# A change to a kernel

A Trainium2 kernel in raw Bass. Each change is traced through the code before it is run; then its result is given, and at the end why.

## The inputs

The reference program's inputs, by name, type and shape:

~~~text
x: float32 [8, 512, 256]
ctx_1024: float32 [8, 1601, 256]
L0_xattn_Wq: float32 [256, 256]
L0_xattn_bq: float32 [256]
L0_xattn_Wk: float32 [256, 256]
L0_xattn_bk: float32 [256]
L0_xattn_Wv: float32 [256, 256]
L0_xattn_bv: float32 [256]
L0_xattn_Wo: float32 [256, 256]
L0_xattn_bo: float32 [256]
L0_ffn_w_gate: float32 [704, 256]
L0_ffn_w_up: float32 [704, 256]
L0_ffn_w_down: float32 [256, 704]
~~~

## The kernel

This version passes the check below. Parts that the changes do not touch are left out, as marked.

~~~python
import concourse.bass as bass
from concourse import mybir
from contextlib import ExitStack
F32 = mybir.dt.float32
BF16 = mybir.dt.bfloat16
I32 = mybir.dt.int32
ALU = mybir.AluOpType
ACT = mybir.ActivationFunctionType
AX = mybir.AxisListType
B, S, E, T, H, D = 8, 512, 256, 1601, 16, 16
I = 704
NC2 = E // 128
QT = S // 128
NKT = 13
# ... lines 15 to 19 left out
HG = 4
NG = H // HG
STEPS = NG * NKT
NB = 16
NF = (I + 127) // 128
FW = [128] * (I // 128) + ([I % 128] if I % 128 else [])
IH = I // 2
# ... lines 27 to 34 left out
K_PARTS = [[0, 0, 1], [0, 1, 2]]
Q_PARTS = [[0, 1, 0], [2, 1, 0]]
HALF = 64
# ... lines 38 to 44 stand in the diff
M_HEADS = QT * FULL + 1
M_GROUP = 2 * M_HEADS
# ... lines 47 to 53 stand in the diff
SLOTS = {
    0: ([("v", 8, "att")], [("ctxT", 0, "early")]),
    1: ([("v", 9, "att")], [("pvT", 3, "late")]),
# ... lines 57 to 64 left out
    10: ([("k", 1, "early")], [("nm", 1, "att")]),
    11: ([("k", 2, "early")], []),
    12: ([("q", 0, "early")], []),
# ... lines 68 to 107 stand in the diff
PRE_SLOTS = {
    5: ([("ctxT", j, "early") for j in range(7)], []),
# ... lines 110 to 119 stand in the diff
    1: ([("pvT", 3, "late")], []), 2: ([("attT", 0, "late")], [("attT", 1, "late")]), 3: ([("o", 0, "late")], []), 4: ([("o", 1, "late")], []),
    5: ([("xqT", 0, "late")], []),
    6: ([("gate", 0, "late"), ("gate", 1, "late")], [("up", 0, "late"), ("up", 1, "late")]),
# ... lines 123 to 131 left out
def slots(kind, n):
    return {"pre": PRE_SLOTS, "tail": TAIL_SLOTS}.get(kind, SLOTS).get(n, ([], []))
PER = {}
for _step in SLOTS.values():
# ... lines 136 to 147 stand in the diff
    1: [("early", "stats", 0)], 2: [("early", "stats", 1)], 3: [("early", "mean", 0)], 5: [("early", "root", 0)], 6: [("early", "apply", 0)], 7: [("early", "apply", 1)],
    12: [("next", "stats", 0), ("next", "stats", 1)], 13: [("next", "mean", 0), ("next", "root", 0)], 14: [("next", "apply", 0), ("next", "apply", 1)],
    47: [("early", "nm", 0)],
}
TAIL_EXTRA = {
    1: DVE_EXTRA[1], 3: [("late", "half", 0)], 4: [("late", "half", 1)], 6: [("late", "hscale", 0)],
    7: [("late", "hpower", 0), ("late", "hscale", 1), ("late", "hpower", 1)], 9: [("late", "hscale", 2), ("late", "hpower", 2)],
# ... lines 155 to 169 stand in the diff
    def __init__(self, kind, i, ahead):
        self.kind, self.i, self.ahead, self.parts = kind, i, ahead, PARTS[kind]
        if kind == "loop" and self.batch("next") < B:
# ... lines 173 to 175 left out
    def count(self, part, per, k):
        return self.batch(part) * per + k
# ... lines 178 to 189 left out
def xattn_ffn(nc, x, ctx_in, wqT, wkT, wvT, woT, bq, bk, bv, bo, w_gate, w_up, w_down, out, scr_k, scr_q):
    es = ExitStack()
    with es:
# ... lines 193 to 196 left out
        def sem(name):
            return es.enter_context(nc.semaphore(name))
        ident = sb("ident", [128, 128])
        wq, wk, wv, wo = (sb(n, [128, NC2, E]) for n in ("wq", "wk", "wv", "wo"))
        one = sb("one", [128, 1])
        bqk, bvc = sb("bqk", [128, 2, NC2]), sb("bvc", [128, NC2])
        bvl, bob = sb("bvl", [128, NC2, 128]), sb("bob", [128, E])
# ... lines 204 to 213 left out
        qstack = sb("qstack", [ROWS, H, S], BF16)
# ... lines 215 to 222 left out
        att = sb("att", [128, QT, E])
# ... lines 224 to 227 left out
        hqT = sb("hqT", [128, NF, 128])
# ... lines 229 to 243 left out
        pvb = ps("pvb", [128, S])
        s_const, s_ones, s_tiny, s_wk, s_w, s_x, s_x1 = (sem(n) for n in ("s_const", "s_ones", "s_tiny", "s_wk", "s_w", "s_x", "s_x1"))
        s_ctx = [sem(f"s_ctx{j}") for j in range(3)]
        s_wraw = [sem("s_wraw0"), sem("s_wraw1")]
        full = {name: sem(f"{name}_full") for name in PER if name != "down0"}
        free = {name: sem(f"{name}_free") for name in PER if name != "down0"}
        st_full, pv_done, pvs_done = (sem(n) for n in ("st_full", "pv_done", "pvs_done"))
# ... lines 251 to 267 stand in the diff
                eng.wait_ge(s, value)
        def iterations(eng, body):
# ... lines 270 to 277 left out
        def job_count(it, job):
            return it.count(job[2], PER[job[0]], job[1] + 1)
# ... lines 280 to 282 left out
        def maxima(it, n):
            part, first, number = ("early", 2 * (n - STEPS + M_LEAD), 2) if n >= STEPS - M_LEAD else ("att", 2 * (n + M_LEAD), 2)
            if it.kind == "first" and n < CATCH_UP:
                first, number = M_GROUP + 3 * n, 3
# ... lines 287 to 308 left out
        def _(sp):
            def x_in(it, part):
                need(sp, full["xnT"], it.count(part, 2, 0))
                if "late" in it.parts:
                    sp.wait_ge(free["gate"], it.count("late", 2 * QT, 2 * QT))
                sp.dma_start(xn[:, :, :], x[it.batch(part), :, :].rearrange("(t p) n -> p t n", p=128)).then_inc(s_x, 16)
            def ctx_in_rows(it, part):
                bi, n1 = it.batch(part), (NKT - 1) * 128
                for n in range(len(CW)):
                    need(sp, k_out[n], it.count(part, 32, 0))
                for piece, (t0, t1) in enumerate(((0, 2), (2, NKT - 1))):
                    sp.dma_start(ctx_rows[:, t0:t1, :], ctx_in[bi, t0 * 128:t1 * 128, :].rearrange("(t p) n -> p t n", p=128)).then_inc(s_ctx[piece], 16)
                sp.dma_start(ctx_rows[0:KROWS[-1], NKT - 1, :], ctx_in[bi, n1:T, :]).then_inc(s_ctx[2], 16)
            def maxima_in(it, g, part):
                sp.wait_ge(nmp_ready, it.count(part, NG, g + 1))
                for a in range(3):
                    sp.dma_start(qstack[MAXROW + a:MAXROW + a + 1, HG * g:HG * (g + 1), :], nmp[:, g % 2, a, :]).then_inc(nm_row[g], 16)
# ... lines 326 to 339 stand in the diff
                need(sp, st_full, it.count("att", HG * STEPS, HG * NKT * (g + 1) if part == "early" else 0))
            def queries_in(it, g, part):
# ... lines 342 to 363 stand in the diff
            def residual_in(it):
                need(sp, s_out, it.count("late", QT * 16, QT * 16))
                sp.dma_start(x1[:, :, :], x[it.batch("att"), :, :].rearrange("(t p) n -> p t n", p=128)).then_inc(s_x1, 16)
            def prologue(it):
                x_in(it, "early")
                ctx_in_rows(it, "early")
                x_in(it, "next")
# ... lines 371 to 378 stand in the diff
                queries_out(it, 1)
                keys_out(it, 1, range(4))
# ... lines 381 to 384 left out
            def body(it):
                has_next, has_early, has_att, has_late = (p in it.parts for p in ("next", "early", "att", "late"))
# ... lines 387 to 393 left out
                if has_early:
                    keys_out(it, 0, range(3))
                    queries_out(it, 0)
# ... lines 397 to 406 stand in the diff
                if has_late:
                    rows_out(it, 0)
                if has_att:
                    maxima_in(it, 3, "att")
                if has_late:
# ... lines 412 to 427 stand in the diff
                if has_early:
                    maxima_in(it, 0, "early")
            iterations(sp, body)
            sp.wait_ge(s_out, B * QT * 16)
        @block.tensor
        def _(pe):
            mm, turn = nc.tensor.matmul, nc.tensor.transpose
# ... lines 435 to 438 left out
            def body(it):
                def shared(job):
# ... lines 441 to 444 left out
                    elif prior is not None:
                        pe.wait_ge(free[prior[0]], 1 + prior[1] if prior[2] == "once" else job_count(it, prior))
                    elif it.kind == "first":
                        before = BANKS.last("pre", 0)
                        pe.wait_ge(free[before[0]], it.count("att", PER[before[0]], before[1] + 1))
# ... lines 450 to 462 left out
                    def c(per, k):
                        return it.count(part, per, k)
# ... lines 465 to 471 left out
                    elif kind == "xnT":
                        if j == 0:
                            pe.wait_ge(xn_ready, c(1, 1))
                        last = rows_T(o, j, xn)
                    elif kind == "q":
                        if it.kind == "pre":
                            pe.wait_ge(s_wk, 6 * 16)
                        if j == 0:
                            pe.wait_ge(free["xnT"], c(2, 2))
                        for h in range(NC2):
                            last = mm(o, wq[:, h, j * 128:(j + 1) * 128], xnT[:, h, :], start=(h == 0), stop=(h == NC2 - 1))
                    elif kind == "k":
# ... lines 484 to 488 left out
                        if j < 4 and it.kind == "pre":
                            pe.wait_ge(free["ctxT"], piece + 1)
                        elif j == 0:
                            pe.wait_ge(free["ctxT"], c(7, 7))
                        for h in range(NC2):
                            last = mm(o[:, 0:w], wk[:, h, m * 128:(m + 1) * 128], ctxT[:, h, COFF[n]:COFF[n] + w], start=(h == 0), stop=(h == NC2 - 1))
                    elif kind == "v":
                        if it.kind == "pre" and j == 0:
                            pe.wait_ge(free["ctxT"], 7)
                            pe.wait_ge(s_w, 5 * 16)
# ... lines 499 to 504 stand in the diff
                    elif kind == "pvT":
                        pe.wait_ge(pvs_done, c(NG, j + 1))
                        for t in range(QT):
                            last = turn(o[:, t * 128:(t + 1) * 128], pvs[:, t * 128:(t + 1) * 128], ident[:, :])
                    elif kind == "attT":
                        pe.wait_ge(att_ready, c(NG, 2 * j + 2))
                        last = rows_T(o, j, att)
                    elif kind == "o":
                        for h in range(NC2):
                            if j == 0:
                                pe.wait_ge(free["attT"], c(2, h + 1))
# ... lines 516 to 528 left out
                    elif kind in ("gate", "up"):
                        t, half = divmod(j, 2)
                        first = (0 if kind == "gate" else I) + half * IH
                        if kind == "gate" and j == 0:
                            pe.wait_ge(free["wT"], 2 * WPIECES)
                        if kind == "gate" and it.kind == "tail" and half == 0:
                            pe.wait_ge(free["xqT"], c(2, t // 2 + 1))
                        elif kind == "gate" and j == 0:
                            pe.wait_ge(free["xqT"], c(2, 2))
                        for h in range(NC2):
                            last = mm(o[:, 0:IH], rowsT[:, h, t * 128:(t + 1) * 128], wguT[:, h, first:first + IH], start=(h == 0), stop=(h == NC2 - 1))
                    elif kind == "hqT":
                        t, half = divmod(j, 2)
                        if half == 0 and it.kind == "tail" and t == QT - 1:
                            pe.wait_ge(hq_tail, 1)
                        elif half == 0:
                            pe.wait_ge(hq_ready, c(QT, t + 1))
# ... lines 546 to 558 stand in the diff
                        raw, rows, _ = raw_piece(p)
                        pe.wait_ge(wq_done, p + 1)
# ... lines 561 to 566 left out
                    last.then_inc(full[kind], 1)
                def scores(n, pair):
                    g, kt = divmod(n, NKT)
                    if it.kind == "first" and n == 0 and pair == 0:
                        for b in range(1, 3):
                            before = BANKS.last("pre", b)
# ... lines 573 to 580 stand in the diff
                    for h in range(2):
                        hd = HG * g + 2 * pair + h
                        if not wide or n == WIDE and pair == 0:
                            need(pe, exp_done[2 * (1 - pair) + h], it.count("att", STEPS, n + pair))
                        elif n > WIDE:
                            pe.wait_ge(exp_done[2 * pair + h], it.count("att", STEPS, n))
                        mm(score_bank(it, n, pair, h)[0:KROWS[kt], :], kstack[:, hd, KOFF[kt]:KOFF[kt] + KROWS[kt]], qstack[:, hd, :], start=True, stop=True).then_inc(st_full, 1)
# ... lines 588 to 595 stand in the diff
                    for t, k0, w, at in tiles:
                        for par in range(2):
# ... lines 598 to 600 left out
                def weighted(n, part):
                    g, kt = divmod(n, NKT)
                    w = KROWS[kt]
# ... lines 604 to 610 stand in the diff
                    for h in range(HG):
                        last = mm(pvb[32 * h:32 * h + D + 1, :], vv[0:w, kt, HG * g + h, :], prob[0:w, n % 2, h, :], start=(kt == 0), stop=(kt == NKT - 1))
                    last.then_inc(pv_done, 1)
                has_att, has_late = "att" in it.parts, "late" in it.parts
                if it.kind == "pre":
                    pe.wait_ge(s_const, 1)
                for n in range(STEPS):
# ... lines 618 to 629 left out
                        weighted(n - 1, "att")
                    elif n == 0 and has_late:
# ... lines 632 to 643 stand in the diff
            copy, activate = nc.scalar.copy, nc.scalar.activation
            for dst, src in ((wk, wkT), (wq, wqT)):
# ... lines 646 to 649 left out
            def weights_in():
# ... lines 651 to 654 left out
                act.dma_start(bob[:, :], bo.rearrange("(o n) -> o n", o=1).broadcast_to([128, E])).then_inc(s_w, 16)
            def raw_in(p):
                dst, rows, _ = raw_piece(p)
# ... lines 658 to 660 left out
                else:
                    act.dma_start(dst, w_down[128 * (p - 4):128 * (p - 3), :]).then_inc(s_wraw[p % 2], 16)
# ... lines 663 to 669 stand in the diff
                        return it.count(part, per, k)
                    act.wait_ge(full[kind], j + 1 if part == "once" else job_count(it, job))
# ... lines 672 to 721 left out
                    elif kind == "hqT":
                        t, half = divmod(j, 2)
# ... lines 724 to 730 left out
                    else:
                        p, half = divmod(j, 2)
                        if p < 4:
                            first = (p // 2) * I + (p % 2) * IH
# ... lines 735 to 742 left out
                    last.then_inc(free[kind], 1)
                    if kind == "wT" and j in (1, 3, 5, 7):
                        raw_in(j // 2 + 2)
                def first_queries():
                    act.wait_ge(q_split, 1)
                    act.dma_start(scr_q[0:128, :, :], qp[:, :, :]).then_inc(q_out, 16)
# ... lines 749 to 759 stand in the diff
                        need(act, pv_done, it.count("att", STEPS, n - 1))
                    for h in range(2):
                        act.wait_ge(st_full, it.count("att", HG * STEPS, HG * n + 2 * pair + h + 1))
                        activate(prob[0:KROWS[kt], n % 2, 2 * pair + h, :], score_bank(it, n, pair, h)[0:KROWS[kt], :], ACT.Exp, scale=SCALE).then_inc(exp_done[2 * pair + h], 1)
                def group_out(g, part):
                    act.wait_ge(pv_done, it.count(part, STEPS, NKT * (g + 1)))
                    if g:
                        act.wait_ge(full["pvT"], it.count(part, NG, g))
                    copy(pvs[:, :], pvb[:, :]).then_inc(pvs_done, 1)
                has_att, has_late = "att" in it.parts, "late" in it.parts
                for n in range(STEPS):
                    if has_att:
                        exps(n, 0)
                    for job in jobs(it, n, 0):
# ... lines 774 to 783 stand in the diff
                        exps(n, 1)
                    for job in jobs(it, n, 1):
# ... lines 786 to 792 left out
        def _(dve):
            v = nc.vector
            v.memset(vv[:, :, :, D:D + 1], 1.0).then_inc(s_ones, 1)
            v.memset(pvb[:, :], 0.0).then_inc(s_ones, 1)
# ... lines 797 to 802 left out
            def body(it):
# ... lines 804 to 809 left out
                def w_linked(ins):
                    made["once"] += 1
                    ins.then_inc(w_link, 1)
                    dve.wait_ge(w_link, made["once"])
                def maximum(job):
# ... lines 815 to 824 left out
                    if j == M_GROUP - 1:
                        dve.wait_ge(max_free, it.count(part, M_BATCH, q + 1))
                        v.tensor_reduce(nmx[:, g % 2, :].rearrange("p (h t) -> p h t", h=HG), cmx[:, g % 2, :, :].rearrange("p h (t n) -> p h t n", t=QT),
# ... lines 828 to 840 stand in the diff
                        v.tensor_tensor(rows, src.rearrange("p (t n) -> p t n", t=2), rows, ALU.add).then_inc(free["o"], 1)
                    elif kind == "gate":
                        t, half = divmod(j, 2)
                        dve.wait_ge(tanh_done, c(2 * QT, j + 1))
                        v.scalar_tensor_tensor(ht[:, t, half * IH:(half + 1) * IH], th[j % 2], 1.0, src[:, 0:IH], op0=ALU.add, op1=ALU.mult).then_inc(free["gate"], 1)
                    elif kind == "up":
                        t, half = divmod(j, 2)
                        dve.wait_ge(free["gate"], c(2 * QT, j + 1))
                        cols = ht[:, t, half * IH:(half + 1) * IH]
                        v.scalar_tensor_tensor(cols, src[:, 0:IH], 0.5, cols, op0=ALU.mult, op1=ALU.mult).then_inc(free["up"], 1)
                    else:
                        v.tensor_tensor(x1[:, j, :], x1[:, j, :], src[:, 0:E], ALU.add).then_inc(free["down"], 1)
                def split_maxima(part, g):
                    def linked(ins, k):
                        ins.then_inc(nm_step, 1)
                        dve.wait_ge(nm_step, it.count(part, 3 * NG, 3 * g + k))
                    dve.wait_ge(free["nm"], it.count(part, NG, g + 1))
# ... lines 858 to 872 left out
                def extra(part, what, k):
                    def c(per, k):
                        return it.count(part, per, k)
# ... lines 876 to 902 left out
                    elif what == "apply":
                        for t in (2 * k, 2 * k + 1):
                            last = v.tensor_scalar(dst[:, t, :], src[:, t, :], mv[:, t, 0:1], rs[:, t:t + 1], ALU.subtract, ALU.mult)
                        if part != "late" and k:
                            last.then_inc(xn_ready, 1)
# ... lines 908 to 910 left out
                        link(v.tensor_reduce(ax[:, :], blocks(xa[:, :]), op=ALU.max, axis=AX.X, apply_absolute_value=True), part)
                    elif what == "xscale":
# ... lines 913 to 918 stand in the diff
                        v.tensor_scalar(mt[:, :], mt[:, :], 1.0, ROUND, ALU.max, ALU.mult).then_inc(xm_ready, 1)
                    elif what == "hround":
# ... lines 921 to 928 left out
                    elif what == "half":
                        two, cols, words = slice(2 * k, 2 * k + 2), slice(32 * k, 32 * (k + 1)), slice(512 * k, 512 * (k + 1))
                        dve.wait_ge(free["o"], c(2, k + 1))
# ... lines 932 to 1010 left out
                for n in range(STEPS):
# ... lines 1012 to 1017 left out
                    for job in todo:
# ... lines 1019 to 1029 stand in the diff
                        if n in W_POWER_AT:
                            weight_powers(W_POWER_AT[n])
# ... lines 1032 to 1037 left out
        def _(pool):
            g_ = nc.gpsimd
            g_.memset(ident[:, :], 0.0).then_inc(c_link, 1)
            g_.memset(one[:, :], 1.0).then_inc(c_link, 1)
            pool.wait_ge(c_link, 2)
# ... lines 1043 to 1054 stand in the diff
                    last = g_.tensor_copy(bvl[:, c, :], bvc[:, c:c + 1].to_broadcast([128, 128]))
                last.then_inc(bvl_ready, 1)
            def body(it):
                def split(whole, parts, step, before, done):
# ... lines 1059 to 1062 left out
                    g_.tensor_tensor(parts[:, 2, :], whole, parts[:, 1, :], ALU.subtract).then_inc(done, 1)
                def work(part, what, k):
                    def c(per, n):
# ... lines 1066 to 1072 stand in the diff
                        split(qx[:, :], qp, q_step, lambda n: c(4, 2 * k + n), q_split)
                    elif what == "k":
                        m, n = divmod(k, 4)
                        w, at = CW[n], COFF[n]
                        if m or it.kind != "pre":
                            pool.wait_ge(free["k"], c(8, k + 1))
                            split(kx[n % 2][:, 0:w], kp[:, :, at:at + w], k_step[m], lambda r: c(8, 2 * n + r), k_split[m])
                    elif what == "xround":
                        m = mt[:, :]
                        pool.wait_ge(xm_ready, c(1, 1))
                        g_.tensor_tensor(xa[:, :], xa[:, :], m, ALU.add).then_inc(xr_step, 1)
# ... lines 1084 to 1089 left out
                    else:
                        y, m = ht[:, k, :], rounding[k] if it.kind == "tail" else mt[:, 0:I]
                        pool.wait_ge(hm_ready, c(QT, k + 1))
                        g_.tensor_tensor(y, y, m, ALU.add).then_inc(h_step, 1)
# ... lines 1094 to 1101 left out
                def weight_rounded(p):
# ... lines 1103 to 1105 left out
                    g_.tensor_tensor(w, w, m, ALU.add).then_inc(w_step, 1)
# ... lines 1107 to 1109 left out
                    g_.tensor_tensor(blocks(w), blocks(w), over(piece_scales(p)[1]), ALU.mult).then_inc(wq_done, 1)
                for n in range(STEPS):
# ... lines 1112 to 1118 stand in the diff
                            weight_scaled(W_SCALE_AT[n])
                        if n in W_POWER_AT:
# ... lines 1121 to 1136 left out
        args.append(nc.dram_tensor(name, a.shape, _mybir.dt.from_np(a.dtype), kind="ExternalInput").ap())
# ... lines 1138 to 1143 left out
~~~

## The check

Each version is built for the chip and then run in the instruction-level simulator with its race detector on. The run must end, and the outputs must be finite and agree with the reference within bounds. A version can fail by a data race, a semaphore race, a deadlock, NaN or inf, wrong values, a read of memory that it has not written, or a refusal by the build. The simulator fills memory that was never written with NaN and refuses most reads of bytes that still belong to an earlier tile. The race detector takes semaphore waits and drains, with what follows from them, as order. Queue order serves between TensorE's matmuls and transposes, except in the row-tile case below; on another engine it does not order a compute instruction's write after an earlier compute instruction's read, whatever the distance. It also counts as data races, when nothing orders them, two engines on one PSUM bank and 32-partition quadrant, reads included; two matmuls from different row tiles of one tiling mode into one bank and quadrant; and two Pool instructions in which different Q7 cores both read or both write the same 16 partitions, the cores being counted from each operand's start partition. A wait on an engine's compute instruction covers its earlier compute instructions. Most reads of SBUF or PSUM bytes last written under another tensor's name are refused, padding included.

## Change 1, to the kernel above

~~~diff
--- before.py
+++ after.py
@@ -38,7 +38,7 @@
 LEAD = 3 * D
 MAXROW = LEAD
 ROWS = HALF + LEAD
-STACK = 12 * 16
+BLOCKS = 6 * 16
 BANK = 512
 FULL = T // BANK
 REST = T - FULL * BANK
@@ -47,7 +47,6 @@
 M_BATCH = NG * M_GROUP
 M_LEAD = 18
 CATCH_UP = 2 * M_LEAD - M_GROUP
-BIAS_AT = STEPS - 7
 WIDE = 35
 SHIFT = {"next": 2, "early": 1, "att": 0, "late": -1}
 PARTS = {"pre": ("early", "next"), "first": ("att", "early", "once", "next"), "loop": ("att", "early", "late"), "last": ("att", "late"), "tail": ("late",)}
@@ -68,40 +67,40 @@
     13: ([("k", 3, "early")], []),
     14: ([("k", 4, "early")], []),
     15: ([("q", 1, "early")], []),
-    16: ([("pvT", 0, "att")], [("xqT", 0, "late")]),
-    17: ([("k", 5, "early")], [("xqT", 1, "late")]),
-    18: ([("k", 6, "early")], []),
-    19: ([("gate", 0, "late")], []),
-    20: ([("gate", 1, "late")], []),
-    21: ([("up", 0, "late")], [("nm", 2, "att")]),
-    22: ([("up", 1, "late"), ("wT", 0, "once")], []),
-    23: ([("gate", 2, "late"), ("wT", 1, "once")], []),
-    24: ([("gate", 3, "late"), ("wT", 2, "once")], []),
-    25: ([("up", 2, "late"), ("wT", 3, "once")], []),
-    26: ([("up", 3, "late")], [("hqT", 0, "late")]),
-    27: ([("gate", 4, "late")], [("hqT", 1, "late")]),
-    28: ([("down0", 0, "late")], []),
-    29: ([("down", 0, "late")], [("pvT", 1, "att")]),
-    30: ([("gate", 5, "late")], []),
-    31: ([("up", 4, "late"), ("wT", 4, "once")], [("hqT", 2, "late")]),
-    32: ([("up", 5, "late"), ("wT", 5, "once")], [("hqT", 3, "late")]),
-    33: ([("gate", 6, "late"), ("wT", 6, "once")], []),
-    34: ([("down0", 1, "late")], []),
-    35: ([("down", 1, "late")], [("nm", 3, "att")]),
-    36: ([("gate", 7, "late"), ("wT", 7, "once")], []),
-    37: ([("up", 6, "late")], [("hqT", 4, "late")]),
-    38: ([("up", 7, "late")], [("hqT", 5, "late")]),
-    39: ([("down0", 2, "late")], []),
-    40: ([("down", 2, "late"), ("wT", 8, "once")], []),
-    41: ([("k", 7, "early")], []),
-    42: ([("v", 0, "early")], [("pvT", 2, "att")]),
-    43: ([("v", 1, "early")], [("hqT", 6, "late"), ("wT", 9, "once")]),
-    44: ([("v", 2, "early")], [("hqT", 7, "late")]),
-    45: ([("down0", 3, "late"), ("wT", 10, "once")], []),
-    46: ([("down", 3, "late"), ("wT", 11, "once")], []),
+    16: ([("k", 5, "early")], []),
+    17: ([("k", 6, "early")], []),
+    18: ([("pvT", 0, "att")], [("xqT", 0, "late")]),
+    19: ([("k", 7, "early")], [("xqT", 1, "late")]),
+    20: ([("gate", 0, "late"), ("bob", 0, "once")], []),
+    21: ([("gate", 1, "late")], [("nm", 2, "att")]),
+    22: ([("up", 0, "late")], []),
+    23: ([("up", 1, "late")], []),
+    24: ([("gate", 2, "late"), ("wT", 0, "once")], []),
+    25: ([("gate", 3, "late"), ("wT", 1, "once")], []),
+    26: ([("up", 2, "late")], []),
+    27: ([("up", 3, "late"), ("wT", 2, "once")], [("hqT", 0, "late")]),
+    28: ([("gate", 4, "late"), ("wT", 3, "once")], [("hqT", 1, "late")]),
+    29: ([("down0", 0, "late")], []),
+    30: ([("down", 0, "late")], []),
+    31: ([("gate", 5, "late")], [("pvT", 1, "att")]),
+    32: ([("up", 4, "late")], [("hqT", 2, "late")]),
+    33: ([("up", 5, "late")], [("hqT", 3, "late")]),
+    34: ([("gate", 6, "late"), ("wT", 4, "once")], [("nm", 3, "att")]),
+    35: ([("down0", 1, "late"), ("wT", 5, "once")], []),
+    36: ([("down", 1, "late")], []),
+    37: ([("gate", 7, "late"), ("wT", 6, "once")], [("hqT", 4, "late")]),
+    38: ([("up", 6, "late"), ("wT", 7, "once")], [("hqT", 5, "late")]),
+    39: ([("up", 7, "late")], []),
+    40: ([("down0", 2, "late")], []),
+    41: ([("down", 2, "late")], [("pvT", 2, "att")]),
+    42: ([("v", 0, "early")], []),
+    43: ([("v", 1, "early")], [("hqT", 6, "late"), ("wT", 8, "once")]),
+    44: ([("v", 2, "early")], [("hqT", 7, "late"), ("wT", 9, "once")]),
+    45: ([("down0", 3, "late")], []),
+    46: ([("down", 3, "late")], []),
     47: ([("v", 3, "early")], [("nm", 0, "early")]),
-    48: ([("v", 4, "early")], []),
-    49: ([("v", 5, "early")], []),
+    48: ([("v", 4, "early")], [("wT", 10, "once")]),
+    49: ([("v", 5, "early")], [("wT", 11, "once")]),
     50: ([("v", 6, "early")], []),
     51: ([("v", 7, "early")], []),
 }
@@ -110,10 +109,8 @@
     8: ([("xnT", j, "early") for j in range(2)], []),
     11: ([("k", j, "early") for j in range(4)], []),
     14: ([("q", 0, "early")], []),
-    35: ([("q", 1, "early")], []),
-    36: ([("k", 4, "early")], []), 37: ([("k", 5, "early")], []), 38: ([("k", 6, "early")], []), 39: ([("k", 7, "early")], []),
-    40: ([("v", 0, "early"), ("v", 1, "early")], []), 42: ([("v", 2, "early"), ("v", 3, "early")], []),
-    44: ([("v", 4, "early"), ("v", 5, "early")], []), 46: ([("v", 6, "early"), ("v", 7, "early")], []),
+    34: ([("q", 1, "early")], []),
+    **{35 + j: ([("k", 4 + j, "early")], []) for j in range(4)}, **{39 + j: ([("v", j, "early")], []) for j in range(8)},
     47: ([("nm", 0, "early")], []),
 }
 TAIL_SLOTS = {
@@ -136,12 +133,12 @@
     for _job in _step[0] + _step[1]:
         PER[_job[0]] = max(PER.get(_job[0], 0), _job[1] + 1)
 DVE_EXTRA = {
-    1: [("late", "norm", 3)], 5: [("late", "stats", 0)], 6: [("late", "stats", 1)], 7: [("late", "mean", 0)],
-    9: [("late", "root", 0)], 10: [("att", "nm", 1), ("late", "apply", 0)], 11: [("late", "apply", 1), ("late", "xmax", 0)],
-    12: [("late", "xscale", 0)], 13: [("late", "xpower", 0)], 15: [("late", "xlast", 0)], 16: [("att", "norm", 0)],
-    21: [("att", "nm", 2)], 22: [("late", "hscale", 0)], 23: [("late", "hpower", 0)], 26: [("late", "hscale", 1)], 27: [("late", "hpower", 1)],
-    29: [("att", "norm", 1)], 32: [("late", "hscale", 2)], 33: [("late", "hpower", 2)], 35: [("att", "nm", 3)], 38: [("late", "hscale", 3)], 39: [("late", "hpower", 3)],
-    42: [("att", "norm", 2), ("next", "stats", 0)], 43: [("next", "stats", 1)], 45: [("next", "mean", 0)], 46: [("next", "root", 0)],
+    1: [("late", "norm", 3)], 5: [("late", "stats", 0)], 6: [("late", "stats", 1)], 7: [("late", "mean", 0)], 8: [("late", "root", 0)],
+    9: [("late", "apply", 0)], 10: [("att", "nm", 1)], 11: [("late", "apply", 1)], 12: [("late", "xmax", 0)], 13: [("late", "xscale", 0)],
+    14: [("late", "xmul", 0)], 15: [("late", "xpower", 0)], 17: [("late", "xlast", 0)], 19: [("att", "norm", 0)],
+    21: [("att", "nm", 2)], 23: [("late", "hscale", 0)], 24: [("late", "hpower", 0)], 27: [("late", "hscale", 1)], 28: [("late", "hpower", 1)],
+    31: [("att", "norm", 1)], 33: [("late", "hscale", 2)], 34: [("late", "hpower", 2)], 35: [("att", "nm", 3)], 39: [("late", "hscale", 3)], 40: [("late", "hpower", 3)],
+    42: [("att", "norm", 2)], 43: [("next", "stats", 0)], 44: [("next", "stats", 1)], 45: [("next", "mean", 0)], 46: [("next", "root", 0)],
     47: [("early", "nm", 0)], 49: [("next", "apply", 0)], 50: [("next", "apply", 1)],
 }
 PRE_EXTRA = {
@@ -155,15 +152,15 @@
     10: [("late", "hscale", 3), ("late", "hround", 3)],
 }
 EXTRAS = {"pre": PRE_EXTRA, "first": DVE_EXTRA, "loop": DVE_EXTRA, "last": DVE_EXTRA, "tail": TAIL_EXTRA}
-W_SCALE_AT = {17: 0, 18: 1, 26: 2, 29: 3, 35: 4, 39: 5}
-W_POWER_AT = {19: 0, 21: 1, 28: 2, 30: 3, 37: 4, 41: 5}
+W_SCALE_AT = {17: 0, 19: 1, 28: 2, 31: 3, 38: 4, 41: 5}
+W_POWER_AT = {20: 0, 22: 1, 30: 2, 33: 3, 40: 4, 43: 5}
 POOL_WORK = {
     0: [("late", "bias", 0)], 10: [("early", "k", 0)], 11: [("early", "k", 1)], 12: [("early", "k", 2)], 13: [("early", "q", 0)],
-    14: [("late", "xround", 0), ("early", "k", 3)], 15: [("early", "k", 4)], 16: [("early", "q", 1)], 18: [("early", "k", 5)], 19: [("early", "k", 6)],
-    23: [("late", "hscaled", 0)], 24: [("late", "hround", 0)], 27: [("late", "hscaled", 1)], 28: [("late", "hround", 1)],
-    33: [("late", "hscaled", 2)], 34: [("late", "hround", 2)], 39: [("late", "hscaled", 3)], 40: [("late", "hround", 3)], 42: [("early", "k", 7)],
+    14: [("early", "k", 3)], 15: [("early", "k", 4)], 16: [("early", "q", 1), ("late", "xround", 0)], 17: [("early", "k", 5)], 18: [("early", "k", 6)], 20: [("early", "k", 7)],
+    24: [("late", "hscaled", 0)], 25: [("late", "hround", 0)], 28: [("late", "hscaled", 1)], 29: [("late", "hround", 1)],
+    34: [("late", "hscaled", 2)], 35: [("late", "hround", 2)], 40: [("late", "hscaled", 3)], 41: [("late", "hround", 3)],
 }
-PRE_POOL = {14: [("early", "q", 0)], 35: [("early", "q", 1)], 36: [("early", "k", 4)], 37: [("early", "k", 5)], 38: [("early", "k", 6)], 39: [("early", "k", 7)]}
+PRE_POOL = {14: [("early", "q", 0)], 34: [("early", "q", 1)], **{35 + j: [("early", "k", 4 + j)] for j in range(4)}}
 TAIL_POOL = {0: POOL_WORK[0], 6: [("late", "hscaled", 0)], 7: [("late", "hround", 0)], 8: [("late", "hround", 1)], 9: [("late", "hround", 2)]}
 LINKS = {"early": 13, "late": 36}
 class Iteration:
@@ -251,17 +248,17 @@
         exp_done = [sem(f"exp_done{h}") for h in range(HG)]
         max_full, max_free, nmx_ready, nmp_ready = (sem(n) for n in ("max_full", "max_free", "nmx_ready", "nmp_ready"))
         dve_link = {"early": sem("early_link"), "late": sem("late_link")}
-        w_link, c_link, nm_step, rec_ready, att_ready, bo_link = (sem(n) for n in ("w_link", "c_link", "nm_step", "rec_ready", "att_ready", "bo_link"))
+        w_link, c_link, nm_step, rec_ready, att_ready = (sem(n) for n in ("w_link", "c_link", "nm_step", "rec_ready", "att_ready"))
         xn_ready, xb_ready, xq_ready, xm_ready, xr_step, xr_ready = (sem(n) for n in ("xn_ready", "xb_ready", "xq_ready", "xm_ready", "xr_step", "xr_ready"))
         q_step, q_split = sem("q_step"), sem("q_split")
         k_step, k_split = [[sem(f"{n}{m}") for m in range(2)] for n in ("k_step", "k_split")]
         k_out, q_out = [sem(f"k_out{n}") for n in range(len(CW))], sem("q_out")
-        k_stack = [sem(f"k_stack{g}") for g in range(NG)]
-        q_stack = [sem(f"q_stack{g}") for g in range(NG)]
+        k_stack = [[sem(f"k_stack{g}_{n}") for n in ("lead", "rest")] for g in range(NG)]
+        q_stack = [[sem(f"q_stack{g}_{n}") for n in ("lead", "rest")] for g in range(NG)]
         nm_row = [sem(f"nm_row{g}") for g in range(NG)]
         tanh_done, hs_ready, hy_ready, hm_ready, h_step, hq_ready, hq_tail = (sem(n) for n in ("tanh_done", "hs_ready", "hy_ready", "hm_ready", "h_step", "hq_ready", "hq_tail"))
         ws_ready, wy_ready, wm_ready, w_step, wq_done = (sem(n) for n in ("ws_ready", "wy_ready", "wm_ready", "w_step", "wq_done"))
-        bvl_ready, bo_full, bo_ready = sem("bvl_ready"), sem("bo_full"), sem("bo_ready")
+        bvl_ready = sem("bvl_ready")
         s_out = sem("s_out")
         def need(eng, s, value):
             if value > 0:
@@ -326,14 +323,16 @@
             def queries_out(it, m):
                 sp.wait_ge(q_split, it.count("early", 2, m + 1))
                 for g in (2 * m, 2 * m + 1):
-                    need(sp, q_stack[g], it.count("early", STACK, 0))
+                    for blocks_in in q_stack[g]:
+                        need(sp, blocks_in, it.count("early", BLOCKS, 0))
                 sp.dma_start(scr_q[m * 128:(m + 1) * 128, :, :], qp[:, :, :]).then_inc(q_out, 16)
             def keys_out(it, m, pieces):
                 for n in pieces:
                     w = CW[n]
                     if n == 0:
                         for g in (2 * m, 2 * m + 1):
-                            need(sp, k_stack[g], it.count("early", STACK, 0))
+                            for blocks_in in k_stack[g]:
+                                need(sp, blocks_in, it.count("early", BLOCKS, 0))
                     sp.wait_ge(k_split[m], it.count("early", 4, n + 1))
                     sp.dma_start(scr_k[m * 128:(m + 1) * 128, :, COFF[n]:COFF[n] + w], kp[:, :, COFF[n]:COFF[n] + w]).then_inc(k_out[n], 16)
             def scores_read(it, g, part):
@@ -342,22 +341,22 @@
                 scores_read(it, g, part)
                 sp.wait_ge(q_out, it.count(part, 32, 16 * (g // 2 + 1)))
                 src = scr_q.rearrange("(h i) a n -> i h a n", i=D)
-                for half in range(2):
+                for rest in range(2):
                     for par in range(2):
-                        for j, a in enumerate(Q_PARTS[half ^ par]):
-                            row = HALF * half + D * j
-                            sp.dma_start(qstack[row:row + D, HG * g + par:HG * (g + 1):2, :], src[:, HG * g + par:HG * (g + 1):2, a, :]).then_inc(q_stack[g], 16)
+                        for j, a in enumerate(Q_PARTS[rest]):
+                            row = HALF * (par ^ rest) + D * j
+                            sp.dma_start(qstack[row:row + D, HG * g + par:HG * (g + 1):2, :], src[:, HG * g + par:HG * (g + 1):2, a, :]).then_inc(q_stack[g][rest], 16)
             def keys_in(it, g, part):
                 scores_read(it, g, part)
                 for n in range(len(CW)):
                     sp.wait_ge(k_out[n], it.count(part, 32, 16 * (g // 2 + 1)))
                 src = scr_k.rearrange("(h i) a n -> i h a n", i=D)
-                for half in range(2):
+                for rest in range(2):
                     for par in range(2):
-                        for j, a in enumerate(K_PARTS[half ^ par]):
-                            row = HALF * half + D * j
+                        for j, a in enumerate(K_PARTS[rest]):
+                            row = HALF * (par ^ rest) + D * j
                             sp.dma_start(kstack[row:row + D, HG * g + par:HG * (g + 1):2, 0:T],
-                                         src[:, HG * g + par:HG * (g + 1):2, a, :]).then_inc(k_stack[g], 16)
+                                         src[:, HG * g + par:HG * (g + 1):2, a, :]).then_inc(k_stack[g][rest], 16)
             def rows_out(it, t):
                 sp.wait_ge(free["down"], it.count("late", QT, t + 1))
                 sp.dma_start(out[it.batch("late"), t * 128:(t + 1) * 128, :], x1[:, t, :]).then_inc(s_out, 16)
@@ -371,8 +370,8 @@
                 sp.wait_ge(c_link, 4)
                 keys_out(it, 0, range(4))
                 keys_in(it, 0, "early")
-                sp.wait_ge(q_stack[0], STACK)
-                sp.wait_ge(k_stack[0], STACK)
+                sp.wait_ge(q_stack[0][0], BLOCKS)
+                sp.wait_ge(k_stack[0][0], BLOCKS)
                 sp.wait_ge(c_link, 6)
                 queries_in(it, 1, "early")
                 keys_in(it, 1, "early")
@@ -397,10 +396,13 @@
                     keys_out(it, 0, range(3, 4))
                     queries_in(it, 0, "early")
                     keys_in(it, 0, "early")
+                    keys_out(it, 1, range(1))
                     queries_out(it, 1)
-                    keys_out(it, 1, range(3))
+                    keys_out(it, 1, range(1, 4))
                 if has_att:
                     maxima_in(it, 2, "att")
+                if has_next:
+                    ctx_in_rows(it, "next")
                 if has_early:
                     queries_in(it, 1, "early")
                     keys_in(it, 1, "early")
@@ -412,16 +414,11 @@
                     rows_out(it, 1)
                 if has_next:
                     x_in(it, "next")
-                if has_late:
-                    rows_out(it, 2)
-                if has_early:
-                    keys_out(it, 1, range(3, 4))
-                if has_next:
-                    ctx_in_rows(it, "next")
                 if has_early:
                     queries_in(it, 2, "early")
                     keys_in(it, 2, "early")
                 if has_late:
+                    rows_out(it, 2)
                     rows_out(it, 3)
                 if has_att:
                     residual_in(it)
@@ -499,6 +496,10 @@
                         w = KROWS[j]
                         for h in range(NC2):
                             last = mm(o[0:w, 0:E], ctxT[:, h, KOFF[j]:KOFF[j] + w], wv[:, h, :], start=(h == 0), stop=(h == NC2 - 1))
+                    elif kind == "bob":
+                        pe.wait_ge(bvl_ready, 1)
+                        for h in range(NC2):
+                            last = mm(o[:, 0:E], bvl[:, h, :], wo[:, h, :], start=(h == 0), stop=(h == NC2 - 1))
                     elif kind == "nm":
                         pe.wait_ge(nmx_ready, c(NG, j + 1))
                         last = turn(o[0:HG * QT, 0:128], nmx[:, j % 2, :], ident[:, :])
@@ -546,13 +547,16 @@
                         for n, f in enumerate(range(4 * half, min(4 * half + 4, NF))):
                             last = turn(o[0:FW[f], n * 128:(n + 1) * 128], ht[:, t, f * 128:f * 128 + FW[f]], ident[:, :])
                     elif kind == "down0":
-                        pe.wait_ge(free["hqT"], c(2 * QT, 2 * j + 2))
+                        pe.wait_ge(free["hqT"], c(2 * QT, 2 * j + 1))
                         for f in range(NF // 2):
                             mm(o[:, 0:E], hqT[0:FW[f], f, :], wdT[0:FW[f], f, :], start=(f == 0), stop=False)
                         return
                     elif kind == "down":
-                        pe.wait_ge(free["hqT"], c(2 * QT, 2 * j + 2))
+                        if it.kind == "tail":
+                            pe.wait_ge(free["hqT"], c(2 * QT, 2 * j + 1))
                         for f in range(0 if it.kind == "tail" else NF // 2, NF):
+                            if f == (4 if it.kind == "tail" else NF // 2):
+                                pe.wait_ge(free["hqT"], c(2 * QT, 2 * j + 2))
                             last = mm(o[:, 0:E], hqT[0:FW[f], f, :], wdT[0:FW[f], f, :], start=(f == 0), stop=(f == NF - 1))
                     else:
                         p, half = divmod(j, 2)
@@ -573,8 +577,9 @@
                             pe.wait_ge(free[before[0]], before[1] + 1)
                     if kt == 0 and pair == 0:
                         pe.wait_ge(nm_row[g], it.count("att", 48, 48))
-                        pe.wait_ge(k_stack[g], it.count("att", STACK, STACK))
-                        pe.wait_ge(q_stack[g], it.count("att", STACK, STACK))
+                        for rest in range(2):
+                            pe.wait_ge(k_stack[g][rest], it.count("att", BLOCKS, BLOCKS))
+                            pe.wait_ge(q_stack[g][rest], it.count("att", BLOCKS, BLOCKS))
                     wide = it.kind == "last" and n >= WIDE
                     if wide and n == WIDE and pair:
                         pe.wait_ge(max_free, B * M_BATCH)
@@ -588,8 +593,8 @@
                 def pair_products(job):
                     part, q, g, j, h0, piece = job
                     if j == 0:
-                        pe.wait_ge(k_stack[g], it.count(part, STACK, STACK))
-                        pe.wait_ge(q_stack[g], it.count(part, STACK, STACK))
+                        pe.wait_ge(k_stack[g][0], it.count(part, BLOCKS, BLOCKS))
+                        pe.wait_ge(q_stack[g][0], it.count(part, BLOCKS, BLOCKS))
                     need(pe, max_free, it.count(part, M_BATCH, q - 1))
                     t, n = divmod(piece, FULL)
                     tiles = [(t, n * BANK, BANK, 0)] if piece < M_HEADS - 1 else [(t, FULL * BANK, REST, t * REST) for t in range(QT)]
@@ -604,7 +609,7 @@
                     if kt == 0:
                         need(pe, pvs_done, it.count(part, NG, g))
                     if it.kind == "first" and n == 0:
-                        pe.wait_ge(bo_ready, 1)
+                        pe.wait_ge(s_ones, 2)
                     if n == 0 or 8 <= n < NKT:
                         pe.wait_ge(free["v"], it.count(part, NKT, n + 1 if n else 8))
                     pe.wait_ge(exp_done[HG - 1], it.count(part, STEPS, n + 1))
@@ -632,12 +637,6 @@
                         weighted(STEPS - 1, "late")
                     for job in products[2:]:
                         pair_products(job)
-                    if it.kind == "pre" and n == BIAS_AT:
-                        pe.wait_ge(s_ones, 2)
-                        pe.wait_ge(bvl_ready, 1)
-                        for c in range(NC2):
-                            last = mm(pvb[:, 0:E], bvl[:, c, :], wo[:, c, :], start=(c == 0), stop=(c == NC2 - 1))
-                        last.then_inc(bo_full, 1)
             iterations(pe, body)
         @block.scalar
         def _(act):
@@ -663,7 +662,7 @@
             def body(it):
                 def take(job):
                     kind, j, part = job
-                    if kind in ("o", "up", "down0", "down"):
+                    if kind in ("o", "up", "down0", "down", "bob"):
                         return
                     src = job_bank(it, job)
                     def c(per, k):
@@ -749,11 +748,11 @@
                     act.wait_ge(c_link, 4)
                     act.wait_ge(q_out, 16)
                     src = scr_q.rearrange("(h i) a n -> i h a n", i=D)
-                    for half in range(2):
+                    for rest in range(2):
                         for par in range(2):
-                            for j, a in enumerate(Q_PARTS[half ^ par]):
-                                row = HALF * half + D * j
-                                act.dma_start(qstack[row:row + D, par:HG:2, :], src[:, par:HG:2, a, :]).then_inc(q_stack[0], 16)
+                            for j, a in enumerate(Q_PARTS[rest]):
+                                row = HALF * (par ^ rest) + D * j
+                                act.dma_start(qstack[row:row + D, par:HG:2, :], src[:, par:HG:2, a, :]).then_inc(q_stack[0][rest], 16)
                 def exps(n, pair):
                     kt = n % NKT
                     if pair == 0:
@@ -774,10 +773,10 @@
                         take(job)
                     if it.kind == "pre" and n == 14:
                         first_queries()
-                        act.wait_ge(q_stack[0], STACK)
-                        act.wait_ge(k_stack[0], STACK)
+                        act.wait_ge(q_stack[0][1], BLOCKS)
+                        act.wait_ge(k_stack[0][1], BLOCKS)
                         weights_in()
-                    if it.kind == "pre" and n == 47:
+                    if it.kind == "first" and n == 4:
                         raw_in(0)
                         raw_in(1)
                     if has_att:
@@ -828,13 +827,15 @@
                                         op=ALU.max, axis=AX.X, negate=True).then_inc(nmx_ready, 1)
                 def take(job):
                     kind, j, part = job
-                    if kind not in ("o", "gate", "up", "down"):
+                    if kind not in ("o", "gate", "up", "down", "bob"):
                         return
                     src = job_bank(it, job)
                     def c(per, k):
                         return it.count(part, per, k)
-                    dve.wait_ge(full[kind], job_count(it, job))
-                    if kind == "o":
+                    dve.wait_ge(full[kind], 1 if part == "once" else job_count(it, job))
+                    if kind == "bob":
+                        v.tensor_tensor(bob[:, :], bob[:, :], src[:, 0:E], ALU.add).then_inc(free["bob"], 1)
+                    elif kind == "o":
                         if j == 0:
                             dve.wait_ge(xb_ready, c(1, 1))
                         rows = x1[:, 2 * j:2 * j + 2, :]
@@ -913,6 +914,7 @@
                         link(scaled(sx[:, :], ax[:, :]), part)
                         link(v.reciprocal(rx[:, :], sx[:, :]), part)
                         link(below(rx[:, :]), part)
+                    elif what == "xmul":
                         link(v.tensor_tensor(blocks(xa[:, :]), blocks(xa[:, :]), over(rx[:, :]), ALU.mult), part)
                     elif what == "xpower":
                         link(v.tensor_scalar(mt[:, :].bitcast(I32), xa[:, :].bitcast(I32), EXPONENT, None, ALU.bitwise_and), part)
@@ -1019,11 +1021,6 @@
                         maximum(job)
                     for job in jobs(it, n, 1):
                         take(job)
-                    if it.kind == "pre" and n == BIAS_AT:
-                        dve.wait_ge(bo_full, 1)
-                        v.tensor_tensor(bob[:, :], bob[:, :], pvb[:, 0:E], ALU.add).then_inc(bo_link, 1)
-                        dve.wait_ge(bo_link, 1)
-                        v.memset(pvb[:, 0:E], 0.0).then_inc(bo_ready, 1)
                     if it.kind == "first":
                         if n in W_SCALE_AT:
                             weight_scales(W_SCALE_AT[n])
@@ -1043,12 +1040,11 @@
             g_.affine_select(out=ident[:, :], in_=ident[:, :], compare_op=ALU.not_equal, fill=1.0, base=0,
                              pattern=[[-1, 128]], channel_multiplier=1).then_inc(s_const, 1)
             pool.wait_ge(s_const, 1)
-            for heads, done in ((slice(0, HG), 4), (slice(HG, H), 6)):
-                if done == 6:
-                    pool.wait_ge(xn_ready, 1)
+            def fill(heads, done):
                 g_.memset(kstack[32:64, heads, :].bitcast(F32), 1.0 + 2.0 ** -23 * 0x3F80).then_inc(c_link, 1)
                 g_.memset(qstack[32:64, heads, :].bitcast(F32), 0.0).then_inc(c_link, 1)
                 pool.wait_ge(c_link, done)
+            fill(slice(0, HG), 4)
             def bias_columns():
                 pool.wait_ge(s_w, 5 * 16)
                 for c in range(NC2):
@@ -1066,7 +1062,7 @@
                         return it.count(part, per, n)
                     if what == "bias":
                         pool.wait_ge(s_x1, c(16, 16))
-                        pool.wait_ge(bo_ready, 1)
+                        pool.wait_ge(free["bob"], 1)
                         g_.tensor_tensor(x1[:, :, :], x1[:, :, :], bob[:, :].unsqueeze(1).to_broadcast([128, QT, E]), ALU.add).then_inc(xb_ready, 1)
                     elif what == "q":
                         pool.wait_ge(free["q"], c(2, k + 1))
@@ -1112,7 +1108,10 @@
                     for part, what, k in {"pre": PRE_POOL, "tail": TAIL_POOL}.get(it.kind, POOL_WORK).get(n, []):
                         if part in it.parts:
                             work(part, what, k)
-                    if it.kind == "pre" and n == BIAS_AT:
+                    if it.kind == "pre" and n == 15:
+                        pool.wait_ge(q_split, 1)
+                        fill(slice(HG, H), 6)
+                    if it.kind == "first" and n == 6:
                         bias_columns()
                     if it.kind == "first":
                         if n in W_SCALE_AT:
~~~

### Trace

1. Hunks in order.
 - `STACK` (192) becomes `BLOCKS` (96); `BIAS_AT` goes.
 - `SLOTS`, `PRE_SLOTS`, `DVE_EXTRA`, `W_*_AT`, `POOL_WORK` and `PRE_POOL` are re-timed; new jobs `("bob", 0, "once")` and `xmul`.
 - Semaphores: `bo_link`, `bo_full`, `bo_ready` removed; `k_stack[g]` and `q_stack[g]` become lead/rest pairs.
 - SP: `queries_out`, `keys_out`, `queries_in`, `keys_in`, prologue and body order change, `ctx_in_rows` moving earlier.
 - PE: `bob` job, split `down0`/`down` waits, stack waits, `s_ones` in `weighted`, the bias block removed.
 - ACT: `raw_in(0)`, `raw_in(1)` move to first n=4; `first_queries` and its waits change.
 - DVE: `bob` taken, `xmul` split off, the bias block removed.
 - Pool: `fill` at pre n=15, `bias_columns` at first n=6, bias waits on `free["bob"]`.

2. Stack counts. For one `rest`, two `par` times three `j` give six DMAs of 16, so 96 = `BLOCKS`. Row placement: the old part was `half ^ par` at row `HALF * half`; the new is `rest` at `HALF * (par ^ rest)`. With par=1, rest=0 the row is 64 and the part list is [0], as before with half=1. The same bytes receive the same data.

3. Do the maxima products read rows covered only by the rest semaphore? `pair_products` waits on `[g][0]`. Lead blocks occupy rows 0..47 for even heads and 64..111 for odd heads. The operands are in lines 598 to 600, left out; `LEAD = 3 * D` and the `par` loop fit 48 rows from `HALF * par`, but the slice is unseen. The full-height `scores` read, `kstack[:, hd, ...]`, waits both indices at 96 per batch.

4. Can the next batch's increments meet an old wait? `keys_in` for early group g first runs `scores_read`, which waits `st_full` through that group's last score. PE issued those scores after both waits, so increments follow them. `queries_out` and `keys_out` wait both halves of the previous batch before overwriting scratch. All these waits ask for complete DMA totals, as the Trainium skill's DMA page requires.

5. `fill` for heads 4..15. Pool runs pre n=14 `("early","q",0)`, then at n=15 waits `q_split` 1 and raises `c_link` to 6. SP waits 6 before `queries_in(it, 1)`. SP's preceding waits are lead stack 0, fed by ACT at n=14 and SP itself. ACT's waits on `[0][1]` are fed by the same issues. None requires `c_link` 6, so no cycle forms, and no DMA overtakes the memset.

6. Removed bias block: its waits were `s_ones` 2, `bvl_ready` 1 and the re-zero of `pvb`. `pvb` is no longer dirtied by the bias; the initial memset remains, and `weighted` at first n=0 waits `s_ones` 2 before writing 17 of each 32 rows. The copy of all of `pvb` therefore still sees zeros in the gaps. The ones column of `vv` has the same cover.

7. The `bob` chain. Who orders DVE's read of `bob[:, :]` after its DMA? Pool at first n=6 waits `s_w` 80, writes `bvl`, raises `bvl_ready`; PE at slot 20 waits it and raises `full["bob"]`; DVE waits 1 and adds one SBUF and one PSUM operand, which is legal. Pool's `bias` waits `free["bob"]` 1 in the first iteration with late work, after first. `PER` is built from `SLOTS`, so the semaphores exist. ACT returns on `bob`, DVE accepts it, and `prior[2] == "once"` gives `1 + 0`. That chain is complete.

8. `down0`. NF=6, so it reads f=0..2; hqT half 0 writes f=0..3, covered by 2j+1. `down` outside the tail starts at f=3 and there waits 2j+2. In the tail it waits 2j+1 first and 2j+2 at f=4. Slots 29/30, 35/36, 40/41, 45/46 put no active job between the halves: wT 5 in slot 35 belongs to first, which has no late part.

9. SP order. k4 to k7 are at slots 14, 16, 17, 19, split at Pool 15, 17, 18, 20; q1 is at 15, split at 16. `keys_out(1, range(1))`, `queries_out`, `keys_out(1, 1..3)` follow production. `ctx_in_rows(next)` waits `k_out` at 32 per early batch, and keys_out 3 is already issued ahead of it. k waits `free["ctxT"]`, so that chain also follows every PE read of `ctx_rows`. `maxima_in(2)` needs nm at slot 21, needed by step 26. Could `ctx_rows` share bytes with a late buffer whose order came from `rows_out(2)` or `x_in`? The allocations are left out, and nothing printed shows sharing.

10. SP later: `queries_in(1)` needs step 25's scores, first wanted by products at n=47. `x_in(next)` needs gate 7 at slot 37; its stats are at DVE 43. `rows_out(2)` and `(3)` precede `residual_in`, which waits for all of `s_out`. These close.

11. DVE/Pool timing. Group 3 maxima end at index 103 = 2(33+18)+1, so n=33, before nm 3 at slot 34; nm 2 ends at n=20 before 21. `xscale` 13, `xmul` 14, `xpower` 15, Pool `xround` 16, `xlast` 17, xqT 18 and 19 run forward. `xmul` keeps the link total, and TAIL_EXTRA uses neither name. hscale/hpower/hscaled/hround at 23/24/24/25 precede hqT 0 at 27; the last set 39/40/40/41 precedes 43.

12. Weights. Piece 0: scale 17, power 20, wT 24, 25; raw 2 is issued after wT 1, wanted at 28. Raw 3 after 28 is wanted at 31, raw 4 after 35 at 38, raw 5 after 38 at 41; wT 10 at 48 follows 43. No wait points backward.

13. pvT 2 moves to slot 41. Does `pvs_done` 3 come by then? `weighted(39)` in step 40 already needs `pvs_done` 3 (kt=0, g=3), so yes. v slots in the loop are unchanged; the pre jobs keep their sequence and count.

14. Weighing: no failing line appears. The riskiest new access is the maxima read on the lead half alone; `pe.wait_ge(k_stack[g][0], ...)` with its `q_stack` twin closes it if the operands stop at 48 rows. Second is the earlier `ctx_rows` load, closed by `need(sp, k_out[n], ...)`. The expected result is a pass, with the unseen lines as the remaining risk.

Verdict before the run: it passes the check (chance of passing: 77 in 100).

### Result

The version passed the check. It also gave the right result on a Trainium2 chip.

## Why change 1 passed

A near version failed with a data race:

~~~text
RaceCondition: Serialization hazard (Pool instruction with Q7 core 2 writing SBUF partitions 32-47 then Pool instruction with Q7 core 0 writing SBUF partitions 32-47): the earlier instruction is Pool instruction #13 and engine Pool is only synchronized with Pool instructions through #12 when the current instruction issues; two Q7 cores both reading, or both writing, the same 16 SBUF partitions at the same time can corrupt data and hang the Pool engine (seen on trn2 hardware). Make the Pool engine wait for the earlier instruction's completion before it issues the current one.
Earlier instruction:
[cut]
~~~

From that version to this one:

~~~diff
--- before.py
+++ after.py
@@ -1110,4 +1110,5 @@
                             work(part, what, k)
                     if it.kind == "pre" and n == 15:
+                        pool.wait_ge(q_split, 1)
                         fill(slice(HG, H), 6)
                     if it.kind == "first" and n == 6:
~~~

The easiest place to break was the Pool block at pre n=15, where `fill(slice(HG, H), 6)` now follows the first query split instead of preceding all the work.

`split` at n=14 ends with a write that carries `.then_inc(done, 1)`, here `q_split`. Its earlier steps are waited for through `q_step`, the last is not. If its operand starts at partition 0, core 2 writes partitions 32-47. `fill` writes `kstack[32:64, ...]`; its cores are counted from partition 32, so core 0 writes 32-47. The rule comes from the check's text and the message: two Q7 cores must not both write the same 16 partitions without a wait. The GPSIMD page adds that consecutive Pool instructions are no barrier between cores.

`pool.wait_ge(q_split, 1)` waits for exactly that last write. The near version lacks only this line. Its message reports core 2 then core 0 on 32-47, with Pool synchronized "only ... through #12" and #13 open. The pair is likely the split's last write and the first `memset` of `fill`; the excerpt cuts the listing.

Before the change, the second fill ran ahead of `body`, and its `pool.wait_ge(c_link, done)` finished it before any split. That same wait still covers the work after it.

The trace in hindsight. The forecast was right, but no step tested two Q7 cores writing the same partitions. Step 5 came nearest: it records that Pool "at n=15 waits `q_split` 1", yet uses it only for deadlock and DMA order. Step 14 called the maxima read the riskiest access; the near version failed at the fill.

Step 6 is incomplete: "its waits were `s_ones` 2, `bvl_ready` 1" omits DVE's waits on `bo_full` 1 and `bo_link` 1. The block's `bo_ready` fed two further waits, replaced by `s_ones` 2 and `free["bob"]` 1. Recounted, the other steps' numbers hold.

Steps 3 and 9 rested on left-out lines (operand heights, allocations). The pass settles both for the simulator, and the chip's right result agrees.

To carry over. When a Pool write whose operand starts at another partition is moved next to other Pool work, count the Q7 cores from each operand's start, and look for a wait on the completion of the last earlier instruction that touches the shared partitions.
